# GAT edge phase: per-edge softmax weights taken from PSUM by the vector engine, without the SBUF staging copy

A Trainium2 kernel in raw Bass, reviewed for correctness before it was run.

## The reference

~~~python
import numpy as np
import jax
import jax.numpy as jnp
def _softmax(x, axis=-1):
    return jax.nn.softmax(x, axis=axis)
def _gelu(x):
    return jax.nn.gelu(x, approximate=True)
def _silu(x):
    return jax.nn.silu(x)
def _sigmoid(x):
    return jax.nn.sigmoid(x)
def _layernorm(x, axis=-1, eps=1e-05):
    m = jnp.mean(x, axis=axis, keepdims=True)
    v = jnp.var(x, axis=axis, keepdims=True)
    return (x - m) / jnp.sqrt(v + eps)
def _scatter_add(tgt, idx, src, axis=0):
    return tgt.at[idx].add(src)
def _segment_sum(src, seg, n):
    return jax.ops.segment_sum(src, seg, n)
kernel_name = 'mk_gnn_ffn_d2_gnn_r64_708143'
def setup_inputs(seed: int=0):
    np.random.seed(seed)
    _w = jnp.asarray
    def _rec_inputs():
        import jax
        import jax.numpy as jnp
        _gk = jax.random.key(seed)
        x = -8.776e-05 + 1 * jax.random.normal(jax.random.fold_in(_gk, 1), (10000, 512), jnp.float32)
        _s = jax.random.randint(jax.random.fold_in(_gk, 2), (2500,), 0, 10000, jnp.int32)
        _d = jax.random.randint(jax.random.fold_in(_gk, 3), (2500,), 0, 10000, jnp.int32)
        _loop = jnp.arange(10000, dtype=jnp.int32)
        src = jnp.concatenate([_s, _d, _loop])
        dst = jnp.concatenate([_d, _s, _loop])
        _o = jnp.argsort(dst, stable=True)
        src = src[_o]
        dst = dst[_o]
        return (x, src, dst)
    x, src, dst = _rec_inputs()
    def _L0_gnn_setup():
        import jax, jax.numpy as jnp
        import numpy as np
        N, E, D, H = (10000, 2500, 512, 8)
        C = D // H
        key = jax.random.key(seed)
        ks = jax.random.split(key, 5)
        x = jax.random.normal(ks[0], (N, D), dtype=jnp.float32)
        edge_index = jax.random.randint(ks[1], (2, E), 0, N, dtype=jnp.int64 if jax.config.jax_enable_x64 else jnp.int32)
        scale = 1.0 / np.sqrt(D).astype(np.float32)
        W_l = jax.random.normal(ks[2], (D, D), dtype=jnp.float32) * scale
        W_r = jax.random.normal(ks[3], (D, D), dtype=jnp.float32) * scale
        att = jax.random.normal(ks[4], (H, C), dtype=jnp.float32) * np.float32(1.0 / np.sqrt(C))
        bias = jnp.zeros((D,), dtype=jnp.float32)
        return {'x': x, 'edge_index': edge_index, 'W_l': W_l, 'W_r': W_r, 'att': att, 'bias': bias}
    _L0_gnn_all = _L0_gnn_setup()
    _L0_gnn_in = {k: v for k, v in _L0_gnn_all.items() if k in ('W_l', 'W_r', 'att', 'bias')}
    del _L0_gnn_all
    def _L0_ffn_setup():
        import jax, jax.numpy as jnp
        import numpy as np
        B, S, D = (8, 64, 512)
        H = 32
        O = 512
        E = 8
        TOP_K = 1
        key = jax.random.key(seed)
        ks = jax.random.split(key, 8)
        sc = 0.02
        return {'x': jax.random.normal(ks[0], (B, S, D), dtype=jnp.float32), 'Wr': jax.random.normal(ks[1], (D, E), dtype=jnp.float32) * sc, 'br': jnp.zeros((E,), dtype=jnp.float32), 'W1': jax.random.normal(ks[2], (E, D, H), dtype=jnp.float32) * sc, 'b1': jnp.zeros((E, H), dtype=jnp.float32), 'W2': jax.random.normal(ks[3], (E, H, O), dtype=jnp.float32) * sc, 'b2': jnp.zeros((E, O), dtype=jnp.float32)}
    _L0_ffn_all = _L0_ffn_setup()
    _L0_ffn_in = {k: v for k, v in _L0_ffn_all.items() if k in ('Wr', 'br', 'W1', 'b1', 'W2', 'b2')}
    del _L0_ffn_all
    def _L1_gnn_setup():
        import jax, jax.numpy as jnp
        import numpy as np
        N_NODES = 50000
        N_EDGES = 6250
        IN_DIM = 512
        OUT_DIM = 512
        key = jax.random.key(seed)
        k1, k2, k3, k4 = jax.random.split(key, 4)
        x = jax.random.normal(k1, (N_NODES, IN_DIM), dtype=jnp.float32)
        edge_index = jax.random.randint(k2, (2, N_EDGES), 0, N_NODES, dtype=jnp.int64)
        W = jax.random.normal(k3, (OUT_DIM, IN_DIM), dtype=jnp.float32) / np.sqrt(IN_DIM)
        b = jax.random.normal(k4, (OUT_DIM,), dtype=jnp.float32) * 0.01
        return {'x': x, 'edge_index': edge_index, 'W': W, 'b': b}
    _L1_gnn_all = _L1_gnn_setup()
    _L1_gnn_in = {k: v for k, v in _L1_gnn_all.items() if k in ('W', 'b')}
    del _L1_gnn_all
    def _L1_ffn_setup():
        import jax, jax.numpy as jnp
        import numpy as np
        K_ACTIVE = 2
        CAP_FACTOR = 4
        def _route(x, hash_proj, k):
            logits = jnp.einsum('td,hde->hte', x, hash_proj)
            cand = jnp.argmax(logits, axis=-1)
            scores = jnp.take_along_axis(logits, cand[..., None], axis=-1)[..., 0]
            cand_t = cand.T
            scores_t = scores.T
            top_s, top_i = jax.lax.top_k(scores_t, k)
            sel = jnp.take_along_axis(cand_t, top_i, axis=1)
            return sel
        def _moe(x, sel, W1, W2):
            T, d = x.shape
            E = W1.shape[0]
            k = sel.shape[1]
            C = CAP_FACTOR * T * k // E
            se = sel.reshape(-1)
            oh = jax.nn.one_hot(se, E, dtype=jnp.int32)
            pos = jnp.take_along_axis(jnp.cumsum(oh, axis=0) - 1, se[:, None], axis=1)[:, 0]
            keep = pos < C
            posc = jnp.where(keep, pos, 0)
            xr = jnp.repeat(x, k, axis=0)
            xr = jnp.where(keep[:, None], xr, 0.0)
            buf = jnp.zeros((E, C, d), x.dtype).at[se, posc].add(xr)
            h = jax.nn.gelu(jnp.einsum('ecd,edf->ecf', buf, W1), approximate=False)
            y = jnp.einsum('ecf,efd->ecd', h, W2)
            out = y[se, posc] * keep[:, None].astype(x.dtype)
            return out.reshape(T, k, d)
        key = jax.random.key(seed)
        k1, k2, k3, k4 = jax.random.split(key, 4)
        B, S, D, F, E, H = (4, 32, 512, 32, 64, 4)
        hidden_states = jax.random.normal(k1, (B, S, D), dtype=jnp.float32)
        hash_proj = jax.random.normal(k2, (H, D, E), dtype=jnp.float32)
        W1 = jax.random.normal(k3, (E, D, F), dtype=jnp.float32) * (1.0 / np.sqrt(D))
        W2 = jax.random.normal(k4, (E, F, D), dtype=jnp.float32) * (1.0 / np.sqrt(F))
        return {'hidden_states': hidden_states, 'hash_proj': hash_proj, 'W1': W1, 'W2': W2}
    _L1_ffn_all = _L1_ffn_setup()
    _L1_ffn_in = {k: v for k, v in _L1_ffn_all.items() if k in ('hash_proj', 'W1', 'W2')}
    del _L1_ffn_all
    return {'x': x, 'src': src, 'dst': dst, 'L0_gnn_W_l': _L0_gnn_in['W_l'], 'L0_gnn_W_r': _L0_gnn_in['W_r'], 'L0_gnn_att': _L0_gnn_in['att'], 'L0_gnn_bias': _L0_gnn_in['bias'], 'L0_ffn_Wr': _L0_ffn_in['Wr'], 'L0_ffn_br': _L0_ffn_in['br'], 'L0_ffn_W1': _L0_ffn_in['W1'], 'L0_ffn_b1': _L0_ffn_in['b1'], 'L0_ffn_W2': _L0_ffn_in['W2'], 'L0_ffn_b2': _L0_ffn_in['b2'], 'L1_gnn_W': _L1_gnn_in['W'], 'L1_gnn_b': _L1_gnn_in['b'], 'L1_ffn_hash_proj': _L1_ffn_in['hash_proj'], 'L1_ffn_W1': _L1_ffn_in['W1'], 'L1_ffn_W2': _L1_ffn_in['W2']}
def reference(x, src, dst, L0_gnn_W_l, L0_gnn_W_r, L0_gnn_att, L0_gnn_bias, L0_ffn_Wr, L0_ffn_br, L0_ffn_W1, L0_ffn_b1, L0_ffn_W2, L0_ffn_b2, L1_gnn_W, L1_gnn_b, L1_ffn_hash_proj, L1_ffn_W1, L1_ffn_W2):
    import jax
    import jax.numpy as jnp
    def _L0_gnn_ref(x, edge_index, W_l, W_r, att, bias):
        import jax, jax.numpy as jnp
        import numpy as np
        N, E, D, H = (10000, 2500, 512, 8)
        C = D // H
        n = x.shape[0]
        self_idx = jnp.arange(n, dtype=edge_index.dtype)
        src = jnp.concatenate([edge_index[0], self_idx])
        dst = jnp.concatenate([edge_index[1], self_idx])
        x_l = (x @ W_l).reshape(n, H, C)
        x_r = (x @ W_r).reshape(n, H, C)
        m = jax.nn.leaky_relu(x_l[src] + x_r[dst], negative_slope=0.2)
        alpha = jnp.einsum('ehc,hc->eh', m, att)
        amax = jax.lax.stop_gradient(jax.ops.segment_max(alpha, dst, num_segments=n))
        ea = jnp.exp(alpha - amax[dst])
        denom = jax.ops.segment_sum(ea, dst, num_segments=n)
        w = ea / jnp.maximum(denom[dst], 1e-16)
        out = jax.ops.segment_sum(w[:, :, None] * x_l[src], dst, num_segments=n)
        out = out.reshape(n, H * C) + bias
        return jax.nn.elu(out) + x
    def _L0_ffn_ref(x, Wr, br, W1, b1, W2, b2):
        import jax, jax.numpy as jnp
        import numpy as np
        B, S, D = (8, 64, 512)
        H = 32
        O = 512
        E = 8
        TOP_K = 1
        b, s, d = x.shape
        xf = x.reshape(-1, d)
        router_logits = xf @ Wr + br
        topk_logits, topk_idx = jax.lax.top_k(router_logits, TOP_K)
        topk_gates = jax.nn.softmax(topk_logits, axis=1)
        out = jnp.zeros((xf.shape[0], O), dtype=x.dtype)
        for k in range(TOP_K):
            idx_k = topk_idx[:, k]
            gate_k = topk_gates[:, k:k + 1]
            for e in range(E):
                h = jax.nn.relu(xf @ W1[e] + b1[e])
                oe = h @ W2[e] + b2[e]
                mask = (idx_k == e)[:, None]
                out = out + jnp.where(mask, gate_k * oe, 0.0)
        return out.reshape(b, s, O)
    def _L1_gnn_ref(x, edge_index, W, b):
        import jax, jax.numpy as jnp
        import numpy as np
        N_NODES = 50000
        N_EDGES = 6250
        IN_DIM = 512
        OUT_DIM = 512
        n = x.shape[0]
        loops = jnp.arange(n, dtype=edge_index.dtype)
        row = jnp.concatenate([edge_index[0], loops])
        col = jnp.concatenate([edge_index[1], loops])
        deg = jax.ops.segment_sum(jnp.ones(row.shape[0], dtype=x.dtype), row, num_segments=n)
        dis = jax.lax.rsqrt(deg)
        norm = dis[row] * dis[col]
        h = x @ W.T + b
        out = jax.ops.segment_sum(norm[:, None] * h[row], col, num_segments=n)
        return jax.nn.relu(out)
    def _L1_ffn_ref(hidden_states, hash_proj, W1, W2):
        import jax, jax.numpy as jnp
        import numpy as np
        K_ACTIVE = 2
        CAP_FACTOR = 4
        def _route(x, hash_proj, k):
            logits = jnp.einsum('td,hde->hte', x, hash_proj)
            cand = jnp.argmax(logits, axis=-1)
            scores = jnp.take_along_axis(logits, cand[..., None], axis=-1)[..., 0]
            cand_t = cand.T
            scores_t = scores.T
            top_s, top_i = jax.lax.top_k(scores_t, k)
            sel = jnp.take_along_axis(cand_t, top_i, axis=1)
            return sel
        def _moe(x, sel, W1, W2):
            T, d = x.shape
            E = W1.shape[0]
            k = sel.shape[1]
            C = CAP_FACTOR * T * k // E
            se = sel.reshape(-1)
            oh = jax.nn.one_hot(se, E, dtype=jnp.int32)
            pos = jnp.take_along_axis(jnp.cumsum(oh, axis=0) - 1, se[:, None], axis=1)[:, 0]
            keep = pos < C
            posc = jnp.where(keep, pos, 0)
            xr = jnp.repeat(x, k, axis=0)
            xr = jnp.where(keep[:, None], xr, 0.0)
            buf = jnp.zeros((E, C, d), x.dtype).at[se, posc].add(xr)
            h = jax.nn.gelu(jnp.einsum('ecd,edf->ecf', buf, W1), approximate=False)
            y = jnp.einsum('ecf,efd->ecd', h, W2)
            out = y[se, posc] * keep[:, None].astype(x.dtype)
            return out.reshape(T, k, d)
        B, S, D = hidden_states.shape
        x = hidden_states.reshape(B * S, D)
        sel = _route(x, hash_proj, K_ACTIVE)
        expert_outputs = _moe(x, sel, W1, W2)
        out = expert_outputs.mean(axis=1)
        return out.reshape(B, S, D)
    edge_index = jnp.stack([src, dst])
    x = x + _L0_gnn_ref(_layernorm(x, axis=-1), edge_index, L0_gnn_W_l, L0_gnn_W_r, L0_gnn_att, L0_gnn_bias)
    x = x + _L0_ffn_ref(_layernorm(x, axis=-1)[None], L0_ffn_Wr, L0_ffn_br, L0_ffn_W1, L0_ffn_b1, L0_ffn_W2, L0_ffn_b2)[0]
    x = x + _L1_gnn_ref(_layernorm(x, axis=-1), edge_index, L1_gnn_W, L1_gnn_b)
    x = x + _L1_ffn_ref(_layernorm(x, axis=-1)[None], L1_ffn_hash_proj, L1_ffn_W1, L1_ffn_W2)[0]
    return x
_drawn_inputs = setup_inputs
def setup_inputs(seed=0):
    import zlib
    import numpy as np
    out = dict(_drawn_inputs(seed))
    spreads = {'L0_gnn_bias': (0.0, 0.1),
     'L0_ffn_br': (0.0, 0.1),
     'L0_ffn_b1': (0.0, 0.382),
     'L0_ffn_b2': (0.0, 0.1)}
    factors = {'L1_gnn_b': 3.787}
    for name, (base, spread) in spreads.items():
        noise = np.random.default_rng([zlib.crc32(name.encode()), seed]).standard_normal(out[name].shape)
        drawn = base * np.exp(spread * noise) if base else spread * noise
        out[name] = jnp.asarray(drawn.astype(out[name].dtype))
    for name, factor in factors.items():
        out[name] = (out[name] * factor).astype(out[name].dtype)
    return out
~~~

## The kernel before

This version passed the check below.

Parts that the change does not touch are left out, as marked.

~~~python
import numpy as np
from contextlib import ExitStack
import concourse.bass as bass
from concourse import mybir
from concourse.alu_op_type import AluOpType as ALU
ACT = mybir.ActivationFunctionType
F32 = mybir.dt.float32
BF16 = mybir.dt.bfloat16
I32 = mybir.dt.int32
U32 = mybir.dt.uint32
AX = mybir.AxisListType
P = 128
N, D = 10000, 512
E = 15000
H, C = 8, 64
DK = D // P
NT = -(-N // P)
NP = NT * P
TAIL = N - (NT - 1) * P
CE = C + 1
XE = H * CE
AW = XE + H
EP, EC = 120, E // 120
ET = -(-E // P)
EQ = -(-ET // 4)
FL = EP * P
NONE = ET * P
NE, FH = 8, 32
FC = NE * FH
ME, MH, MF = 64, 4, 32
MC = ME * MF
CAP = 4 * N * 2 // ME
SLOTS = -(-CAP // P)
WR = 6
LISTED = (2 * N + ME * (P - 1)) // P
DROPPED = 200000.0
SKIP = 20000.0
BIG = 1.0e30
EPS = 1e-5
SLOPE = 0.2
# ... lines 41 to 51 left out
def gnn_ffn(nc, x, xTt, src, dst, Wl, Wr, att, gbias, Wc0, b1c, W2e, b2e, WT, bG, hashp, M1, M2, out):
    ctx = ExitStack()
    with ctx:
        def sb(name, shape, dt=F32, on=None):
            return (on or ctx).enter_context(nc.sbuf_tensor(name, shape, dt))
        phase = []
        def sem(name):
            phase.append(nc.alloc_semaphore(name=name))
# ... lines 60 to 65 left out
        def sems(name, n):
            return [sem(f"{name}{i}") for i in range(n)]
        psum = ctx.enter_context(nc.psum_tensor("psum", [P, 8, 512], F32))
        bank = [psum[:, i, :] for i in range(8)]
        pair = [psum[:, 4 + 2 * i:6 + 2 * i, 0:XE // 2] for i in range(2)]
        XL = nc.dram_tensor("xl_rows", [NP, D], F32).ap()
        XR = nc.dram_tensor("xr_rows", [NP, D], F32).ap()
        XX = nc.dram_tensor("residual_rows", [NP, D], F32).ap()
        EO = nc.dram_tensor("edge_sums0", [NONE + 16, AW], F32).ap()
        X2 = nc.dram_tensor("x2_rows", [NP, D], F32).ap()
        GR = nc.dram_tensor("gcn_rows", [NP, D], F32).ap()
        EO2 = nc.dram_tensor("edge_sums1", [NONE + 16, D], F32).ap()
        FD = nc.dram_tensor("flat_dst", [FL + P], F32).ap()
        FS = nc.dram_tensor("flat_src", [FL + P], F32).ap()
        RRR = nc.dram_tensor("window_resets", [EP, 2 * P], F32).ap()
# ... lines 81 to 115 left out
        w_att, w_proj, w_rest = (nc.alloc_semaphore(name=n) for n in ("w_att", "w_proj", "w_rest"))
        w_wl, w_wr = sem("w_wl"), sem("w_wr")
        def mm4(ps, lhs, rhs):
            for k in range(DK):
# ... lines 120 to 193 left out
        (a_cs, a_cw, a_bn, a_mv, a_ve, a_rs, a_nm, a_sc, a_mm, a_xl, a_xr, a_m, a_lr, a_la, a_al, a_dis, a_aw,
         a_cp, a_sc2, a_re, a_lr2, a_so, a_ni, a_ab, a_xb) = (
            sem("a_" + n) for n in ("cs cw bn mv ve rs nm sc mm xl xr m lr la al dis aw cp sc2 re lr2 so ni ab xb").split())
        (c_pool, c_id, c_int, c_ef, c_pad, c_flat, c_win, c_ne, c_rr, c_tab, c_len, c_dg, c_dgm, c_mk, c_mkt, c_tr,
         c_kd, c_idx, c_st, h_oh, h_mm, h_deg) = (
            sem("i_" + n) for n in ("pool id int ef pad flat win ne rr tab len dg dgm mk mkt tr kd idx st oh mm deg").split())
        EG = -(-EC // 4)
        def counted_in(t):
# ... lines 202 to 453 left out
                        dve.wait_ge(a_st[s], 16 * (t // 4))
                        dve.wait_ge(a_sr[s], 16 * (t // 4))
                        dve.wait_ge(a_m, t - 3)
                    nc.vector.scalar_tensor_tensor(xl[:, s, :], bank[2 + h], rs[:, s, :], gb_b[:],
                                                   ALU.mult, ALU.add).then_inc(a_xl, 1)
                    nc.vector.scalar_tensor_tensor(xr[:, s, :], bank[4 + h], rs[:, s, :], gb_b[:],
                                                   ALU.mult, ALU.subtract).then_inc(a_xr, 1)
                def add(t):
                    s, h = t % 4, t % 2
                    dve.wait_ge(a_xl, t + 1)
                    dve.wait_ge(a_xr, t + 1)
                    if t >= 2:
                        dve.wait_ge(a_la, t - 1)
                    nc.vector.tensor_tensor(mm[:, h, :], xl[:, s, :], xr[:, s, :], ALU.add)\
                        .then_inc(a_m, 1)
                def leaky(t):
                    h = t % 2
                    dve.wait_ge(a_m, t + 1)
                    nc.vector.scalar_tensor_tensor(mm[:, h, :], mm[:, h, :], SLOPE, mm[:, h, :],
                                                   ALU.mult, ALU.max).then_inc(a_lr, 1)
                def logit(t):
                    dve.wait_ge(a_la, t + 1)
                    nc.vector.tensor_reduce(selfa[:, t, :], heads(la[:, t % 2, :]), AX.X, ALU.add).then_inc(a_al, 1)
                def centred(t):
                    if t == 0:
                        centre(wl, 6, 1)
                        centre(wr, 7, 2)
                tiles_in_turn(NT, ((0, stats), (1, centred), (2, evac_r), (0, gather_stats), (2, add), (0, onehots),
                                   (4, logit), (2, leaky), (3, tables), (0, counted), (0, block_att)))
                dve.wait_ge(a_al, NT)
                dve.wait_ge(a_ab, 4 * DK)
                dve.wait_ge(c_kd, 2)
                dve.wait_ge(a_ni, 1)
            @block.tensor
            def _(pe):
                pe.wait_ge(c_id, 1)
                for w, b, loaded in ((wl, 6, w_wl), (wr, 7, w_wr)):
                    pe.wait_ge(loaded, 16)
                    for k in range(DK):
                        last = nc.tensor.matmul(bank[b], ones[:], w[:, k, :], start=(k == 0), stop=(k == DK - 1))
                    last.then_inc(a_cs, 1)
                def project(t):
                    h = t % 2
                    pe.wait_ge(a_lt[t % 4], 16 * (t // 4 + 1))
                    if t >= 2:
                        pe.wait_ge(a_xl, t - 1)
                        pe.wait_ge(a_xr, t - 1)
                    if t == 0:
                        pe.wait_ge(a_cw, 1)
                    mm4(bank[2 + h], xT[:, t % 4, :, :], wl)
                    if t == 0:
                        pe.wait_ge(a_cw, 2)
                    mm4(bank[4 + h], xT[:, t % 4, :, :], wr).then_inc(a_mm, 1)
                def count(t):
                    q = counted_in(t)
                    if q is None:
                        return
                    pe.wait_ge(h_oh, q + 1)
                    if q == 0:
                        pe.wait_ge(c_mk, 1)
                    to = bank[1][:, P:P + NT] if q % 2 == 0 else bank[0][:, 0:NT]
                    for c in columns(q):
                        last = nc.tensor.matmul(to, ohl[:, q % 4, c % 4, :], ohh[:, q % 4, c % 4, :], start=(c == 0),
                                                stop=(c == EC - 1), skip_group_check=True)
                    last.then_inc(h_mm, 1)
                def tables(t):
                    if t == 7:
                        pe.wait_ge(c_dg, 1)
                        nc.tensor.matmul(bank[1][:, 0:EP], ones[0:EP, :], dgf[:], start=True, stop=True).then_inc(c_dgm, 1)
                        for a, rows in enumerate((win[:, 1, 0:P], win[:, 0, 0:P])):
                            last = nc.tensor.transpose(bank[6][:, a * EP:(a + 1) * EP], rows, ident[0:EP, 0:EP])
                        last.then_inc(c_tr, 1)
                    if t == 9:
                        pe.wait_ge(c_mk, 1)
                        nc.tensor.transpose(bank[7][:, 0:P], mk[:], ident[:]).then_inc(c_mkt, 1)
                    if t == 74:
                        pe.wait_ge(h_deg, 1)
                        pe.wait_ge(c_kd, 2)
                        pe.wait_ge(c_idx, 1)
                        nc.tensor.matmul(bank[6][:, 0:NT], upto[:], cin[:], start=True, stop=True)
                        nc.tensor.matmul(bank[7][:, 0:NT], ones[:], cin[:], start=True, stop=True).then_inc(a_cp, 1)
                tiles_in_turn(NT, ((0, project), (1, count), (0, tables)))
        end_phase(pa)
        ml = sb("ml", [P, AW])
        mg = sb("mg", [P, AW])
        pb = ExitStack()
        gl = sb("gl", [P, 16, D], F32, pb)
        gr = sb("gr", [P, 8, D], F32, pb)
        md = sb("md", [P, 2, 4, P], F32, pb)
        rst = sb("rst", [P, 2, 2 * P], F32, pb)
        me = sb("me", [P, 4, D], F32, pb)
        mT = sb("mT", [P, 8, DK, P], F32, pb)
        mR = sb("mR", [P, 8, DK, P], F32, pb)
        pf = sb("pf", [P, 2, P], F32, pb)
        mx = sb("mx", [P, 2, P], F32, pb)
        dd = sb("dd", [P, 2, P], F32, pb)
        ea = sb("ea", [P, 2, P], F32, pb)
        sm = sb("sm", [P, 2, 4, P], F32, pb)
        vv = sb("vv", [P, 8, XE], F32, pb)
        wt = sb("wt", [P, 2, 4, H], F32, pb)
        eo = sb("eo", [P, 2, 4, AW], F32, pb)
        b_gl, b_gr = sems("b_gl", 16), sems("b_gr", 8)
        b_md, b_rs, b_st = sems("b_md", 2), sems("b_rs", 2), sems("b_st", 2)
        (b_m, b_t, b_mT, b_at, b_pf, b_mx, b_d, b_e, b_et, b_wt, b_wo, b_mo, b_S, b_v, b_s, b_r, b_0) = (
            sem("b_" + n) for n in "m t mT at pf mx d e et wt wo mo S v s r 0".split())
        def quad(u):
            return range(4 * u, min(4 * u + 4, ET)) if 0 <= u < EQ else ()
        with nc.Block() as block:
            @block.sync
            def _(sp):
                def tables(u):
                    h = u % 2
                    if u >= 2:
                        sp.wait_ge(b_S, u - 1)
                    sp.dma_start(md[:, h, :, :].rearrange("p j c -> p (j c)"),
                                 FD[4 * u * P:4 * (u + 1) * P].partition_broadcast(P)).then_inc(b_md[h], 16)
                    if u >= 2:
                        sp.wait_ge(b_mx, u - 1)
                    sp.dma_start(rst[:, h, :], bass.AP(RRR.tensor, 4 * u * 2 * P, [[2 * P, 4], [0, P // 4], [1, 2 * P]]))\
                        .then_inc(b_rs[h], 16)
                def store(u):
                    ws = quad(u)
                    sp.wait_ge(b_r, ws[-1] + 1)
                    sp.wait_ge(b_mo, u + 1)
                    sp.dma_start(EO[ws[0] * P:(ws[-1] + 1) * P, :].rearrange("(j p) c -> p j c", p=P),
                                 eo[:, u % 2, 0:len(ws), :]).then_inc(b_st[u % 2], 16)
                for u in range(EQ + 2):
                    if u < EQ:
                        tables(u)
                    if u >= 2:
                        store(u - 2)
                for k in range(2):
                    sp.wait_ge(b_st[k], 16 * len(range(k, EQ, 2)))
            @block.gpsimd
            def _(pool):
                for w in range(ET):
                    if w >= 16:
                        pool.wait_ge(b_v, w - 15)
                    pool.indirect_dma_start(gl[:, w % 16, :], None, XL, bass.IndirectOffsetOnAxis(idx[:, 0, w:w + 1], 0),
                                            bounds_check=NP - 1, oob_is_err=False).then_inc(b_gl[w % 16], 16)
                    if w >= 8:
                        pool.wait_ge(b_m, w - 7)
                    pool.indirect_dma_start(gr[:, w % 8, :], None, XR, bass.IndirectOffsetOnAxis(idx[:, 1, w:w + 1], 0),
                                            bounds_check=NP - 1, oob_is_err=False).then_inc(b_gr[w % 8], 16)
            @block.vector
            def _(dve):
                nc.vector.memset(ml[:], 0.0).then_inc(b_0, 1)
                nc.vector.memset(mg[:], 0.0).then_inc(b_0, 1)
                def both(w):
                    dve.wait_ge(b_gl[w % 16], 16 * (w // 16 + 1))
                    dve.wait_ge(b_gr[w % 8], 16 * (w // 8 + 1))
                    if w >= 4:
                        dve.wait_ge(b_t, w - 3)
                    nc.vector.tensor_tensor(me[:, w % 4, :], gl[:, w % 16, :], gr[:, w % 8, :], ALU.add).then_inc(b_m, 1)
                def prefix(u):
                    h = u % 2
                    dve.wait_ge(b_rs[h], 16 * (u // 2 + 1))
                    dve.wait_ge(b_at, u + 1)
                    nc.vector.tensor_tensor_scan(pf[:, h, :], rst[:, h, 0:P], bank[2 + h][:, 0:P], 0.0,
                                                 ALU.add, ALU.max).then_inc(b_pf, 1)
                def maxima(u):
                    h = u % 2
                    dve.wait_ge(b_pf, u + 1)
                    if u >= 2:
                        dve.wait_ge(b_et, u - 1)
                    nc.vector.tensor_tensor_scan(mx[:, h, ::-1], rst[:, h, 2 * P - 1:P - 1:-1], pf[:, h, ::-1], 0.0,
                                                 ALU.add, ALU.max).then_inc(b_mx, 1)
                def below(u):
                    h = u % 2
                    dve.wait_ge(b_mx, u + 1)
                    if u >= 2:
                        dve.wait_ge(b_e, u - 1)
                    nc.vector.tensor_tensor(dd[:, h, :], bank[2 + h][:, 0:P], mx[:, h, :], ALU.subtract).then_inc(b_d, 1)
                def same_run(u):
                    h = u % 2
                    dve.wait_ge(b_md[h], 16 * (u // 2 + 1))
                    if u >= 2:
                        dve.wait_ge(b_s, 4 * (u - 1))
                    nc.vector.tensor_tensor(sm[:, h, :, :], md[:, h, :, :],
                                            kd[:, 4 * u:4 * u + 4].unsqueeze(2).to_broadcast([P, 4, P]),
                                            ALU.is_equal).then_inc(b_S, 1)
                def weigh(w):
                    u, j = w // 4, w % 4
                    dve.wait_ge(b_wt, u + 1)
                    if w >= 8:
                        dve.wait_ge(b_s, w - 7)
                    nc.vector.tensor_tensor(heads(vv[:, w % 8, :], CE)[:, :, 0:C], heads(gl[:, w % 16, :]),
                                            wt[:, u % 2, j, :].unsqueeze(2).to_broadcast([P, H, C]),
                                            ALU.mult).then_inc(b_v, 1)
                for u in range(EQ + 2):
                    ws, mid, old = quad(u), u - 1 if 1 <= u <= EQ else None, quad(u - 2)
                    for k in range(4):
                        for w in ws[k:k + 1]:
                            both(w)
                        if k == 1 and mid is not None:
                            prefix(mid)
                        if k == 2 and mid is not None:
                            below(mid)
                        for w in old[k:k + 1]:
                            weigh(w)
                        if k == 0 and mid is not None:
                            same_run(mid)
                        if k == 1 and mid is not None:
                            maxima(mid)
                dve.wait_ge(b_0, 2)
            @block.tensor
            def _(pe):
                def turn(w):
                    pe.wait_ge(b_m, w + 1)
                    if w >= 2:
                        pe.wait_ge(b_mT, w - 1)
                    tr4(bank[w % 2], me[:, w % 4, :]).then_inc(b_t, 1)
                def logits(u):
                    pe.wait_ge(b_mT, quad(u)[-1] + 1)
                    if u >= 2:
                        pe.wait_ge(b_mo, u - 1)
                    for a, rows in enumerate((mT, mR)):
                        for k in range(DK):
                            for w in quad(u):
                                j = w % 4
                                last = nc.tensor.matmul(bank[2 + u % 2][32 * j:32 * j + 32, 0:P], attw[:, a, k, :],
                                                        rows[:, w % 8, k, :], start=(a == 0 and k == 0),
                                                        stop=(a == 1 and k == DK - 1))
                    last.then_inc(b_at, 1)
                def weights(u):
                    h = u % 2
                    pe.wait_ge(b_e, u + 1)
                    nc.tensor.transpose(bank[2 + h][:, P:2 * P], ea[:, h, :], ident[:])
                    nc.tensor.transpose(bank[2 + h][:, 2 * P:3 * P], mx[:, h, :], ident[:]).then_inc(b_et, 1)
                def sums(w):
                    u, j = w // 4, w % 4
                    pe.wait_ge(b_S, u + 1)
                    pe.wait_ge(b_v, w + 1)
                    pe.wait_ge(b_wo, u + 1)
                    if w >= 2:
                        pe.wait_ge(b_r, w - 1)
                    for a in range(2):
                        last = nc.tensor.matmul(pair[w % 2][:, a, :], sm[:, u % 2, j, :],
                                                vv[:, w % 8, a * XE // 2:(a + 1) * XE // 2], start=True, stop=True)
                    last.then_inc(b_s, 1)
                for u in range(EQ + 2):
                    ws, mid, old = quad(u), u - 1 if 1 <= u <= EQ else None, quad(u - 2)
                    if mid is not None:
                        logits(mid)
                    for k in range(4):
                        for w in ws[k:k + 1]:
                            turn(w)
                        if k == 3 and mid is not None:
                            weights(mid)
                        for w in old[k:k + 1]:
                            sums(w)
            @block.scalar
            def _(act):
                def turned(w):
                    act.wait_ge(b_t, w + 1)
                    if w >= 8:
                        act.wait_ge(b_at, w // 4 - 1)
                    act.activation(mR[:, w % 8, :, :].rearrange("p k n -> p (k n)"), bank[w % 2], ACT.Relu)
                    act.activation(mT[:, w % 8, :, :].rearrange("p k n -> p (k n)"), bank[w % 2], ACT.Copy)\
                        .then_inc(b_mT, 1)
                def expo(u):
                    h = u % 2
                    act.wait_ge(b_d, u + 1)
                    if u >= 2:
                        act.wait_ge(b_et, u - 1)
                    act.activation(ea[:, h, :], dd[:, h, :], ACT.Exp).then_inc(b_e, 1)
                def of_heads(a):
                    return a.rearrange("p (j m) -> p j m", j=4)[:, :, 0:H]
                def largest(u):
                    h = u % 2
                    act.wait_ge(b_et, u + 1)
                    if u >= 2:
                        act.wait_ge(b_v, 4 * (u - 1))
                    act.activation(wt[:, h, :, :], of_heads(bank[2 + h][:, P:2 * P]), ACT.Copy).then_inc(b_wt, 1)
                    if u >= 2:
                        act.wait_ge(b_s, 4 * (u - 1))
                    act.activation(vv[:, 4 * h:4 * h + 4, :].rearrange("p j (h c) -> p j h c", h=H)[:, :, :, C],
                                   of_heads(bank[2 + h][:, P:2 * P]), ACT.Copy).then_inc(b_wo, 1)
                    if u >= 2:
                        act.wait_ge(b_st[h], 16 * (u // 2))
                    act.activation(eo[:, h, :, XE:AW], of_heads(bank[2 + h][:, 2 * P:3 * P]), ACT.Copy).then_inc(b_mo, 1)
                def results(w):
                    u, j = w // 4, w % 4
                    act.wait_ge(b_s, w + 1)
                    act.activation(eo[:, u % 2, j, 0:XE].rearrange("p (a c) -> p a c", a=2), pair[w % 2], ACT.Copy)\
                        .then_inc(b_r, 1)
                for u in range(EQ + 2):
                    ws, mid, old = quad(u), u - 1 if 1 <= u <= EQ else None, quad(u - 2)
                    for k in range(4):
                        for w in ws[k:k + 1]:
                            turned(w)
                        if k == 3 and mid is not None:
                            expo(mid)
                        for w in old[k:k + 1]:
                            results(w)
                    if mid is not None:
                        largest(mid)
        pm = ExitStack()
        mdg = sb("mdg", [P, H, P], F32, pm)
        mxm = sb("mxm", [P, H, P], F32, pm)
        mgt = sb("mgt", [P, H, P], F32, pm)
        mmx = sb("mmx", [P, 2, H], F32, pm)
        mfo = sb("mfo", [P, H], F32, pm)
        (m_cs, m_cc, m_ld, m_dg, m_x, m_ad, m_c, m_e, m_t, m_ev, m_s, m_f, m_st) = (
            sem("m_" + n) for n in "cs cc ld dg x ad c e t ev s f st".split())
        with nc.Block() as block:
            @block.gpsimd
            def _(pool):
                for k in range(2):
                    pool.wait_ge(b_st[k], 16 * len(range(k, EQ, 2)))
                pool.indirect_dma_start(ml[:], None, EO, bass.IndirectOffsetOnAxis(mrow[:, 1:2], 0),
                                        bounds_check=ET * P - 1, oob_is_err=False).then_inc(m_ld, 16)
                pool.indirect_dma_start(mg[:], None, EO, bass.IndirectOffsetOnAxis(mrow[:, 0:1], 0),
                                        bounds_check=ET * P - 1, oob_is_err=False).then_inc(m_ld, 16)
                pool.wait_ge(m_f, 3)
                pool.indirect_dma_start(EO, bass.IndirectOffsetOnAxis(mrow[:, 0:1], 0), mg[:], None,
                                        bounds_check=ET * P - 1, oob_is_err=False).then_inc(m_st, 16)
                pool.wait_ge(m_st, 16)
            @block.vector
            def _(dve):
                dve.wait_ge(m_cs, 1)
                nc.vector.scalar_tensor_tensor(wc[:], bank[7][:, 0:FC + NE].unsqueeze(1).to_broadcast([P, DK, FC + NE]),
                                               -1.0 / D, wc[:], ALU.mult, ALU.add).then_inc(m_cc, 1)
                dve.wait_ge(m_cc, 1)
                dve.wait_ge(m_ld, 32)
                for a in range(2):
                    own = slice(4 * a, 4 * a + 4)
                    nc.vector.tensor_tensor(mdg[:, own, :], ident[:].unsqueeze(1).to_broadcast([P, 4, P]),
                                            ml[:, XE + 4 * a:XE + 4 * a + 4].unsqueeze(2).to_broadcast([P, 4, P]), ALU.mult)\
                        .then_inc(m_dg, 1)
                for a in range(2):
                    dve.wait_ge(m_x, a + 1)
                    nc.vector.tensor_tensor(mxm[:, 4 * a:4 * a + 4, :], bank[a].rearrange("p (h v) -> p h v", h=4),
                                            mkn[:].unsqueeze(1).to_broadcast([P, 4, P]), ALU.add).then_inc(m_ad, 1)
                for a in range(2):
                    dve.wait_ge(m_ad, a + 1)
                    nc.vector.tensor_reduce(mmx[:, 0, 4 * a:4 * a + 4], mxm[:, 4 * a:4 * a + 4, :], AX.X, ALU.max)\
                        .then_inc(m_c, 1)
                dve.wait_ge(m_c, 2)
                nc.vector.tensor_tensor(mmx[:, 1, :], mmx[:, 0, :], mg[:, XE:AW], ALU.max).then_inc(m_c, 1)
                dve.wait_ge(m_c, 3)
                for a in range(2):
                    own = slice(4 * a, 4 * a + 4)
                    nc.vector.tensor_tensor(mxm[:, own, :], mxm[:, own, :],
                                            mmx[:, 1, own].unsqueeze(2).to_broadcast([P, 4, P]), ALU.subtract).then_inc(m_c, 1)
                nc.vector.tensor_tensor(mfo[:], mg[:, XE:AW], mmx[:, 1, :], ALU.subtract).then_inc(m_c, 1)
                dve.wait_ge(m_e, 3)
                nc.vector.tensor_tensor(heads(mg[:, 0:XE], CE), heads(mg[:, 0:XE], CE),
                                        mfo[:].unsqueeze(2).to_broadcast([P, H, CE]), ALU.mult).then_inc(m_f, 1)
                dve.wait_ge(m_c, 6)
                nc.vector.tensor_copy(mg[:, XE:AW], mmx[:, 1, :]).then_inc(m_f, 1)
                dve.wait_ge(m_f, 2)
                dve.wait_ge(m_s, 1)
                nc.vector.tensor_tensor(mg[:, 0:XE].rearrange("p (a c) -> p a c", a=2),
                                        mg[:, 0:XE].rearrange("p (a c) -> p a c", a=2), pair[0], ALU.add)\
                    .then_inc(m_f, 1)
            @block.tensor
            def _(pe):
                pe.wait_ge(b_r, ET)
                pe.wait_ge(b_mo, EQ)
                for k in range(DK):
                    last = nc.tensor.matmul(bank[7][:, 0:FC + NE], ones[:], wc[:, k, :], start=(k == 0), stop=(k == DK - 1))
                last.then_inc(m_cs, 1)
                for a in range(2):
                    pe.wait_ge(m_dg, a + 1)
                    nc.tensor.matmul(bank[a], ones[:], mdg[:, 4 * a:4 * a + 4, :].rearrange("p h v -> p (h v)"),
                                     start=True, stop=True).then_inc(m_x, 1)
                for a in range(2):
                    pe.wait_ge(m_e, a + 1)
                    for h in range(4):
                        last = nc.tensor.transpose(bank[2 + a][:, h * P:(h + 1) * P], mxm[:, 4 * a + h, :], ident[:])
                    last.then_inc(m_t, 1)
                for a in range(2):
# ... lines 827 to 832 left out
            def _(act):
# ... lines 834 to 839 left out
                for a in range(2):
                    act.wait_ge(m_t, a + 1)
                    act.activation(mgt[:, 4 * a:4 * a + 4, :].rearrange("p h v -> p (h v)"), bank[2 + a], ACT.Copy)\
                        .then_inc(m_ev, 1)
        pm.close()
        end_phase(pb)
        pc = ExitStack()
        ai = sb("ai", [P, 12, AW], F32, pc)
# ... lines 848 to 875 left out
        (c_mn, c_df, c_f, c_s, c_den, c_rd, c_w, c_ta, c_ts, c_o, c_ex, c_xq, c_x1, c_nm, c_sq, c_ve, c_rs,
         c_tr1, c_x1T, c_up, c_hb, c_m8, c_i8, c_ix, c_oh, c_hm, c_trh, c_hT, c_dn, c_x2, c_nm2, c_sq2, c_ve2, c_rs2,
         c_sc, c_gs, c_b2) = (
            sem("c_" + n) for n in ("mn df f s den rd w ta ts o ex xq x1 nm sq ve rs tr1 x1T up hb m8 i8 ix oh hm "
                                    "trh hT dn x2 nm2 sq2 ve2 rs2 sc gs b2").split())
        NG4 = -(-NT // 4)
        def last4(b):
# ... lines 883 to 897 left out
        with nc.Block() as block:
# ... lines 899 to 1153 left out
            def _(act):
# ... lines 1155 to 1169 left out
                def copy1(t):
                    act.wait_ge(c_tr1, t + 1)
                    if t >= 2:
                        act.wait_ge(c_up, t - 1)
                    act.activation(x1T[:, t % 2, :, :].rearrange("p k n -> p (k n)"), bank[4 * (t % 2)], ACT.Copy)\
                        .then_inc(c_x1T, 1)
                def spread1(t):
# ... lines 1177 to 1183 left out
                def copy_h(t):
                    h = t % 2
                    act.wait_ge(c_trh, t + 1)
                    if t >= 2:
                        act.wait_ge(c_dn, t - 1)
                    act.activation(hT[:, h, :, :].rearrange("p k n -> p (k n)"), bank[2 + 4 * h][:, 0:FC], ACT.Copy)
                    act.activation(hTb[:, h, :], bank[2 + 4 * h][:, FC:FC + P], ACT.Copy).then_inc(c_hT, 1)
                def spread2(t):
                    act.wait_ge(c_nm2, t // 4 + 1)
# ... lines 1193 to 1214 left out
        d_md, d_S, d_s, d_out, d_ws, d_hs, d_wc, d_0 = (
            sem("d_" + n) for n in ("md", "S", "s", "out", "ws", "hs", "wc", "0"))
        with nc.Block() as block:
            @block.sync
# ... lines 1219 to 1288 left out
            def _(act):
                for w in range(ET):
# ... lines 1291 to 1293 left out
                    act.wait_ge(d_s, w + 1)
                    act.activation(go[:, u % 3, j, :], bank[j], ACT.Copy).then_inc(d_out, 1)
        n_ld, n_s, n_f, n_st = (sem("n_" + n) for n in "ld s f st".split())
        with nc.Block() as block:
            @block.gpsimd
# ... lines 1299 to 1320 left out
        X3 = nc.dram_tensor("x3_rows", [NP, D], F32).ap()
        XN3 = nc.dram_tensor("n3_rows", [NP, D], F32).ap()
        IDX = nc.dram_tensor("slot_tokens", [(ME * SLOTS + LISTED), P], I32).ap()
        IDXF = IDX.rearrange("r (p o) -> (r p) o", o=1)
# ... lines 1325 to 1377 left out
        idf = sb("idf", [P, 2, P], F32, pe_)
        g_c = sem("g_c")
        g_ld, g_t, g_tr, g_rw, g_rw2 = (sem(n) for n in ("g_ld", "g_t", "g_tr", "g_rw", "g_rw2"))
        e_ld, e_lx, e_le, e_s3, e_sn, e_id = (
            sems("e_" + n, k) for n, k in (("ld", 4), ("lx", 8), ("le", 8), ("s3", 8), ("sn", 4), ("id", 1)))
        (e_co, e_lo, e_0, e_y, e_try, e_yT, e_g, e_z, e_r, e_x3, e_nm, e_sq, e_ve, e_rs, e_n3, e_tr, e_nT, e_lg, e_lc, e_m8, e_i8,
         e_cd, e_ab, e_ti, e_at, e_rk, e_pk, e_sl, e_oh, e_vm, e_os, e_cu, e_pre, e_jk, e_pl, e_tw, e_p2, e_k1,
         e_k2, e_w, e_i, e_is, e_sk, e_tot, e_w1) = (
            sem("e_" + n) for n in ("co lo 0 y try yT g z r x3 nm sq ve rs n3 tr nT lg lc m8 i8 cd ab ti at rk pk sl oh vm os "
                                    "cu pre jk pl tw p2 k1 k2 w i is sk tot w1").split())
        NG4 = -(-NT // 4)
        def members(b):
# ... lines 1390 to 1397 left out
        p_v = [nc.alloc_semaphore(name=f"p_v{s}") for s in range(WR)]
        EARLY = 3
# ... lines 1400 to 1403 left out
        with nc.Block() as block:
# ... lines 1405 to 1753 left out
            def _(act):
                def copy_y(t):
                    act.wait_ge(e_try, t + 1)
                    if t >= 2:
                        act.wait_ge(e_g, t - 1)
                    act.activation(yT[:, t % 2, :, :].rearrange("p k n -> p (k n)"), bank[0], ACT.Copy).then_inc(e_yT, 1)
                def relu(t):
                    h = t % 2
                    act.wait_ge(e_z, t + 1)
                    act.activation(er[:, t % 4, :], er[:, t % 4, :], ACT.Relu, scale=dis[:, t:t + 1]).then_inc(e_r, 1)
                def copy_n(t):
                    act.wait_ge(e_tr, t + 1)
                    if t >= 2:
                        act.wait_ge(e_lg, t - 1)
                    act.activation(x3T[:, t % 2, :, :].rearrange("p k n -> p (k n)"), bank[4], ACT.Copy)\
                        .then_inc(e_nT, 1)
                def copy_logits(t):
                    act.wait_ge(e_lg, t + 1)
                    if t >= 4:
                        act.wait_ge(e_i8, t - 3)
                    act.activation(lg[:, t % 4, :, :].rearrange("p h e -> p (h e)"), bank[6 + t % 2][:, 0:MH * ME], ACT.Copy)\
                        .then_inc(e_lc, 1)
                def spread(t):
# ... lines 1777 to 1796 left out
        YL = nc.dram_tensor("slot_outputs", [LISTED * P + P, D], F32).ap()
# ... lines 1798 to 1810 left out
        p_ld, p_st = sems("p_ld", 8), sems("p_st", 3)
        p_clear, p_cp = sem("p_clear"), sem("p_cp")
        z_eq, z_bs, z_f, z_ix, z_g, z_0, z_st = (sem("z_" + n) for n in "eq bs f ix g 0 st".split())
        p_tr, p_T, p_up, p_h, p_dn, p_ye, p_yo = (sem("p_" + n) for n in "tr T up h dn ye yo".split())
        NG = -(-LISTED // 4)
        def tiles(g):
# ... lines 1817 to 1819 left out
        with nc.Block() as block:
# ... lines 1821 to 1879 left out
            def _(act):
                def weights(g):
                    if g >= WR:
                        act.wait_ge(p_up, g - WR + 1)
                    for t in tiles(g):
                        e = act.value_load(trow[0:1, t + 2 * P:t + 2 * P + 1], min_val=0, max_val=ME - 1)
                        act.activation(we1[:, g % WR, t % 4, :].unsqueeze(1), w1all[:, bass.ds(e, 1), :], ACT.Copy)\
                            .then_inc(p_cp, 1)
                def gelu(g):
# ... lines 1889 to 1893 left out
                def odd_result(t):
# ... lines 1895 to 1897 left out
                    act.wait_ge(p_dn, t + 1)
                    act.activation(yo[:, t % 12, :], bank[4 + t % 4], ACT.Copy).then_inc(p_yo, 1)
                def store(g):
                    n = len(tiles(g))
# ... lines 1902 to 1967 left out
        q_ld, q_x, q_st = sems("q_ld", 3), sems("q_x", 3), sems("q_st", 3)
        q_eq, q_bs, q_f, q_g, q_ix, q_a, q_b = (sem("q_" + n) for n in "eq bs f g ix a b".split())
        with nc.Block() as block:
            @block.sync
# ... lines 1972 to 2046 left out
_INS = ["x", "xTt", "src", "dst", "Wl", "Wr", "att", "gbias", "Wc0", "b1c", "W2e", "b2e", "WT", "bG", "hashp", "M1", "M2"]
def kernel(x, src, dst, L0_gnn_W_l, L0_gnn_W_r, L0_gnn_att, L0_gnn_bias, L0_ffn_Wr, L0_ffn_br, L0_ffn_W1, L0_ffn_b1,
# ... lines 2049 to 2067 left out
    for name in _INS:
        v = np.ascontiguousarray(flat[name])
        arrays["in_" + name] = v
        aps.append(nc.dram_tensor("in_" + name, v.shape, mybir.dt.from_np(v.dtype), kind="ExternalInput").ap())
    out = nc.dram_tensor("out_0", (N, D), F32, kind="ExternalOutput").ap()
# ... lines 2073 to 2076 left out
~~~

## The change

The edge phase transposes the exponentials of each group of four windows into PSUM, and the scalar engine used to copy them into an SBUF tile `wt` before the vector engine scaled the gathered rows. The change drops `wt`, its copy and its semaphore `b_wt`, and `weigh` multiplies by the transposed columns directly in PSUM. `weigh` now starts once the scalar engine has finished with that bank, as counted by `b_mo`. The tensor engine holds the next logits for the same bank until the earlier group has been weighed, as counted by `b_v`.

~~~diff
--- before.py
+++ after.py
@@ -549,14 +549,13 @@
         dd = sb("dd", [P, 2, P], F32, pb)
         ea = sb("ea", [P, 2, P], F32, pb)
         sm = sb("sm", [P, 2, 4, P], F32, pb)
         vv = sb("vv", [P, 8, XE], F32, pb)
-        wt = sb("wt", [P, 2, 4, H], F32, pb)
         eo = sb("eo", [P, 2, 4, AW], F32, pb)
         b_gl, b_gr = sems("b_gl", 16), sems("b_gr", 8)
         b_md, b_rs, b_st = sems("b_md", 2), sems("b_rs", 2), sems("b_st", 2)
-        (b_m, b_t, b_mT, b_at, b_pf, b_mx, b_d, b_e, b_et, b_wt, b_wo, b_mo, b_S, b_v, b_s, b_r, b_0) = (
-            sem("b_" + n) for n in "m t mT at pf mx d e et wt wo mo S v s r 0".split())
+        (b_m, b_t, b_mT, b_at, b_pf, b_mx, b_d, b_e, b_et, b_wo, b_mo, b_S, b_v, b_s, b_r, b_0) = (
+            sem("b_" + n) for n in "m t mT at pf mx d e et wo mo S v s r 0".split())
         def quad(u):
             return range(4 * u, min(4 * u + 4, ET)) if 0 <= u < EQ else ()
         with nc.Block() as block:
             @block.sync
@@ -633,13 +632,13 @@
                                             kd[:, 4 * u:4 * u + 4].unsqueeze(2).to_broadcast([P, 4, P]),
                                             ALU.is_equal).then_inc(b_S, 1)
                 def weigh(w):
                     u, j = w // 4, w % 4
-                    dve.wait_ge(b_wt, u + 1)
+                    dve.wait_ge(b_mo, u + 1)
                     if w >= 8:
                         dve.wait_ge(b_s, w - 7)
                     nc.vector.tensor_tensor(heads(vv[:, w % 8, :], CE)[:, :, 0:C], heads(gl[:, w % 16, :]),
-                                            wt[:, u % 2, j, :].unsqueeze(2).to_broadcast([P, H, C]),
+                                            bank[2 + u % 2][:, P + 32 * j:P + 32 * j + H].unsqueeze(2).to_broadcast([P, H, C]),
                                             ALU.mult).then_inc(b_v, 1)
                 for u in range(EQ + 2):
                     ws, mid, old = quad(u), u - 1 if 1 <= u <= EQ else None, quad(u - 2)
                     for k in range(4):
@@ -666,8 +665,9 @@
                 def logits(u):
                     pe.wait_ge(b_mT, quad(u)[-1] + 1)
                     if u >= 2:
                         pe.wait_ge(b_mo, u - 1)
+                        pe.wait_ge(b_v, 4 * (u - 1))
                     for a, rows in enumerate((mT, mR)):
                         for k in range(DK):
                             for w in quad(u):
                                 j = w % 4
@@ -721,11 +721,8 @@
                     return a.rearrange("p (j m) -> p j m", j=4)[:, :, 0:H]
                 def largest(u):
                     h = u % 2
                     act.wait_ge(b_et, u + 1)
-                    if u >= 2:
-                        act.wait_ge(b_v, 4 * (u - 1))
-                    act.activation(wt[:, h, :, :], of_heads(bank[2 + h][:, P:2 * P]), ACT.Copy).then_inc(b_wt, 1)
                     if u >= 2:
                         act.wait_ge(b_s, 4 * (u - 1))
                     act.activation(vv[:, 4 * h:4 * h + 4, :].rearrange("p j (h c) -> p j h c", h=H)[:, :, :, C],
                                    of_heads(bank[2 + h][:, P:2 * P]), ACT.Copy).then_inc(b_wo, 1)
~~~

## The check

The check is the build for the chip, then a run in the instruction-level simulator with its race detector on. The run must end, and the outputs must be finite and agree with the reference within bounds. The ways it can end:

A. it passes
B. a data race: two accesses to the same memory (SBUF, PSUM or DRAM) that nothing orders, a PSUM bank conflict among them
C. a semaphore race: a wait that different increments can meet, or an increment or clear that is not ordered with a wait and can change what the wait sees
D. deadlock or hang: instructions wait on each other for ever, whether the build finds the cycle, the simulator stops, or the run times out
E. NaN or inf turns up in an output or on the way
F. wrong values: finite, but they differ from the reference by more than the check allows
G. a read of memory that was never written or still holds another tile's data, or an access out of bounds
H. the build refuses the kernel: no space, an operand or instruction that the hardware rules do not allow, or a check of the builder such as low-precision accumulation
I. the chip stops the program with an error

## The review, before the run

Constants: `ET` = 118 windows and `EQ` = 30 groups; group 29 holds windows 116 and 117 only.

**Bank 2+u%2, the place that deserves the least trust.**
- PE `logits(u)` writes columns 0:P. DVE `prefix` and `below` read them. PE `weights(u)` writes P:3P. ACT `largest(u)` reads P:3P. DVE `weigh` now reads P:2P as well.
- A collision is judged by bank and quadrant, not by column (the Trainium skill, "PSUM — Partial Sum Buffer"). The new read must therefore be apart from every other engine's access to the bank.
- ACT against DVE: `weigh` waits `dve.wait_ge(b_mo, u + 1)`. `b_mo` sits on the last activation of `largest(u)`, and ACT is in order, so both ACT reads are over. Waiting on `b_wo` would have left the `2 * P:3 * P` read in flight.
- PE write before DVE read: `b_et` to ACT, then `b_mo` to DVE, a transitive chain.
- DVE read before the next PE write: the next writer is `logits(u+2)`, which waits `b_v >= 4*(u+1)`. That is every window of groups 0..u. For `logits(2)` the wait is 4, covering windows 0..3.
- `weights(u+2)` follows that logits call on PE, and `largest(u+2)` follows `b_et`. While group u-2 is weighed, PE and ACT work on group u-1 in the other bank.
- The merge block reuses banks 2 and 3. Its PE stream first waits `b_r >= ET`, which implies `sums(117)`, and that call waited for `b_v` = 118.

**The removed ACT wait on `b_v`.**
- It protected `wt`, which is gone.
- The `vv` column write still waits `b_s >= 4*(u-1)`. Each `sums(w)` waits `b_v >= w+1`, so the old ordering still holds there.
- DVE and ACT write disjoint columns of `vv`. They are now more strictly ordered than before.

**Deadlock.**
- PE runs `logits(u)` in trip u+1. In trip u it has already run `sums` for group u-2, which needed `b_v >= 4*(u-1)`. The new PE wait is therefore already met in program order.
- The stricter `b_mo` wait adds the `b_st` wait of `largest(u)`. That needs `store(u-2)`, hence `results` of group u-2 in ACT trip u, `sums` in PE trip u and `weigh` in DVE trip u.
- The dependent `weigh` of group u comes in DVE trip u+2, and `largest(u)` ends ACT trip u+1. SP's `tables(u)`, ahead of that store, needs `same_run(u-2)` and `maxima(u-2)` from DVE trip u-1. Every edge points backwards.
- Tail: `logits(29)` asks for `b_v` = 112, out of 118 increments. `weigh(117)` asks for `b_mo` = 30, exactly `EQ`.

**Semaphores.** `b_v` has only DVE as producer and `b_mo` only ACT. The new waits precede the end of the phase. `b_wt` disappears from both the names and the string, so the 16 unpacked names still match the 16 allocated.

**Layout.** `of_heads` splits P columns as `j=4` by 32 and keeps 0:H. Its element (j, m) is therefore column `P + 32*j + m`, matching `P + 32 * j:P + 32 * j + H`. The broadcast to [P, H, C] matches the `heads(gl...)` shape.

**Operand rules.** The instruction has one PSUM input and one SBUF input, within the limit of one PSUM tensor for VectorE. Reads are fp32 and 4-byte aligned. The kernel already passes broadcast PSUM views and PSUM second inputs to DVE. All operands start at partition 0.

**Uninitialised reads.** The transpose writes all 128 columns of P:2P before any read. In group 29 only j = 0 and 1 are weighed.

**Numerics.** The removed step was an fp32 Copy, so the products do not change.

**Residual risk.** Some omitted line could still name `wt` or `b_wt`, or the detector could hold a stricter view of the bank than the one traced.

Chances: A 93%, B 3%, C 0.5%, D 1%, E 0.3%, F 0.7%, G 0.5%, H 0.8%, I 0.2%.

Forecast: A

## The result

The version passed the check. It also gave the right result on a Trainium2 chip.

## An earlier try

An earlier version of this change failed with a data race:

~~~text
PsumBankConflict: PSUM bank conflict (core 0): Activation READ(psum) and the earlier DVE READ(psum) both use PSUM bank 2, partitions 0-31, and nothing orders them: the earlier instruction is DVE instruction #738 and engine Activation is only synchronized with DVE instructions through #736. Two engines may not access one 2048-byte PSUM bank within the same 32-partition quadrant at the same time, reads included and whether or not their bytes overlap (here partitions 0-127 on DVE and 0-127 on Activation): the bank is one single-ported RAM per partition and the hardware does not arbitrate. On trn2 the NEFF runs to completion and NRT reports TRAINIUM_NC_ERROR_TYPE_PSUM_COLLISION (NRT_EXEC_COMPLETED_WITH_ERR, code 1004), a colliding read can return corrupted data and a colliding Activation or DVE write is mostly dropped; measured for every pairing of a PE write, an Activation read or write and a DVE read or write in one block, clean across quadrants and across banks. Order the two with a semaphore wait, or put them on different banks. (neuron-cc's scheduler fences such pairs, in a pass concourse does not run; Tile serializes the accesses to each PSUM bank.)
[cut]
~~~

From that version to this one:

~~~diff
--- before.py
+++ after.py
@@ -627,19 +627,19 @@
                     h = u % 2
                     dve.wait_ge(b_md[h], 16 * (u // 2 + 1))
                     if u >= 2:
                         dve.wait_ge(b_s, 4 * (u - 1))
                     nc.vector.tensor_tensor(sm[:, h, :, :], md[:, h, :, :],
                                             kd[:, 4 * u:4 * u + 4].unsqueeze(2).to_broadcast([P, 4, P]),
                                             ALU.is_equal).then_inc(b_S, 1)
                 def weigh(w):
                     u, j = w // 4, w % 4
-                    dve.wait_ge(b_et, u + 1)
+                    dve.wait_ge(b_mo, u + 1)
                     if w >= 8:
                         dve.wait_ge(b_s, w - 7)
                     nc.vector.tensor_tensor(heads(vv[:, w % 8, :], CE)[:, :, 0:C], heads(gl[:, w % 16, :]),
                                             bank[2 + u % 2][:, P + 32 * j:P + 32 * j + H].unsqueeze(2).to_broadcast([P, H, C]),
                                             ALU.mult).then_inc(b_v, 1)
                 for u in range(EQ + 2):
                     ws, mid, old = quad(u), u - 1 if 1 <= u <= EQ else None, quad(u - 2)
                     for k in range(4):
                         for w in ws[k:k + 1]:
~~~

## Which parts matter

Each of these was run through the same check:

- the change without its part at lines 557 to 558 (from `(b_m, b_t, b_mT, b_at, b_pf, b_mx, b_d, b_e, b_et, b_wt, b_wo, b_mo, b`) of the kernel before: passed the check

## Why

The change adds one new kind of access: DVE now reads the transposed weights from `bank[2 + u % 2]`. The bank already served PE writes, DVE reads of columns 0:P and ACT reads of P:3P. Two engines in one bank and quadrant must be ordered even if both only read and their columns differ. So the new read must be ordered against ACT as well as PE.

**ACT reads against the DVE read.** The earlier try decides this place. There `weigh` waited `dve.wait_ge(b_et, u + 1)`. `b_et` says that the transposes have landed, so the data was ready. It is also what releases `largest(u)`, which reads the same bank twice. ACT and DVE were then both free to read after one signal, with nothing between them. The check reported Activation READ and DVE READ on PSUM bank 2.

The only edit from that version to this one is `dve.wait_ge(b_mo, u + 1)`. `b_mo` is incremented by the last activation in `largest(u)`, the copy of `2 * P:3 * P`. The other ACT read of the bank comes before it in the same stream, so both are over when `weigh` starts. `b_wo` would have been a near miss, since it fires with the `2 * P:3 * P` read still to come (not run).

**PE write before the DVE read.** `b_et` releases ACT and ACT raises `b_mo`, so the chain from transposes to `weigh` is unbroken without a direct `b_et` wait.

**DVE read before the next PE write.** The next writer of the bank is `logits(u+2)`. It now waits `pe.wait_ge(b_v, 4 * (u - 1))`, taken with its own group number. The same order already existed: `logits(u)` runs in PE trip u+1, and in trip u PE ran `sums` over `quad(u-2)`, each with `pe.wait_ge(b_v, w + 1)`. The last of those windows needs `b_v` at 4*(u-1), the very value of the new wait. The line makes the dependence visible but adds no order. A kernel without it was not run.

**The removed ACT wait.** `act.wait_ge(b_v, 4 * (u - 1))` guarded the reuse of `wt`, which is gone. The columns of `vv` at index `C` of each head, which take the weights themselves, keep their own guard, `act.wait_ge(b_s, 4 * (u - 1))`.

**Progress.** `b_mo` comes later than the old `b_wt`: before the activation that raises it, `largest(u)` also waits `act.wait_ge(b_st[h], 16 * (u // 2))`. That needs `store(u-2)`, which needs `results` of group u-2 in ACT trip u. `largest(u)` ends ACT trip u+1 and `weigh` of group u stands in DVE trip u+2, so the added dependence points backwards. The run ended, as this predicts.

**Values.** `of_heads` takes column 32*j + m of the P-wide block, and the new slice is `P + 32 * j:P + 32 * j + H`. The dropped step was an fp32 Copy. An offset one block off would have given finite wrong weights (not run).

**The name list.** The version that kept the old list, with `b_wt` still allocated, passed too. That part is tidying.

The evidence does not settle whether the later start of `weigh` costs time.

## On a chip

The version gave the right result on a Trainium2 chip, so correctness there is shown for that run. Speed is open, as no timing is shown: the Trainium skill's "VectorE: DVE Perf Modes" gives a PSUM source a higher fixed cost per VectorE instruction than an SBUF source, and the code makes `weigh` wait for a later ACT instruction.

## The review in hindsight

The forecast was right. The deciding step was to treat the bank, not the columns, as the thing to order, and to check which ACT instruction carries `b_mo`: "Waiting on `b_wo` would have left the `2 * P:3 * P` read in flight." The earlier try failed on that kind of overlap, with the still earlier signal `b_et`, and moving the wait to `b_mo` cured it.

One small looseness: the bank section gives the new `b_v` wait in `logits` as what orders DVE's read before PE's next write. The deadlock section then finds that wait "already met in program order" because of `sums`. The review did not draw the conclusion that the line adds no order.

## What to carry to other kernels

When a staging copy out of PSUM is removed and another engine reads the bank directly, list every engine that still touches that bank and quadrant, readers included. A semaphore that says the data is ready does not by itself keep two readers apart: check that the new reader waits for the other reader's last access to the bank, as the step from `b_et` to `b_mo` shows, and that the next accesses to the bank by other engines wait for the new read. The Trainium skill's "PSUM — Partial Sum Buffer" gives the rule per bank and quadrant, so disjoint columns are no defence.
